# A change to a kernel

A Trainium2 kernel in raw Bass. Each change is traced through the code before it is run; then its result is given, and at the end why.

## The kernel

This version passes the check below. Parts that the changes do not touch are left out, as marked.

~~~python
from contextlib import ExitStack
import numpy as np
import concourse.bass as bass
from concourse import mybir
F32 = mybir.dt.float32
BF16 = mybir.dt.bfloat16
I32 = mybir.dt.int32
U32 = mybir.dt.uint32
ALU = mybir.AluOpType
ACT = mybir.ActivationFunctionType
AX = mybir.AxisListType
P = 128
SELU_ALPHA = 1.6732632423543772
SELU_SCALE = 1.0507009873554805
EPS = 1e-5
TWO_ONES = float(np.array([0x3F803F80], np.uint32).view(np.float32)[0])
# ... lines 17 to 23 stand in the diff
    NB = BINS1 - 1
    HD = D // H
    T = B * L // P
    F = g_wi.shape[1]
    FC = F // P
    E = e_wi.shape[0]
    NG = 4
    TG = T // NG
    GTOK = TG * P
    BG = GTOK // L
# ... lines 34 to 41 stand in the diff
    NC = T * CAND // P
    XWW = 3 * D + 4 * E
    MAXRI = T * CAND // CAP
    assert (L, D, NB, HD, P // CAND, CAP) == (64, P, 32, 8, TG, P)
    st = ExitStack()
    with st:
        def dram(name, shape, dt):
            return nc.dram_tensor(name, shape, dt, kind="Internal").ap()
        def sb(name, shape, dt, where=st):
# ... lines 51 to 57 stand in the diff
        ident_bf = sb("ident_bf", [P, P], BF16)
        lower = sb("lower", [P, P], BF16)
# ... lines 60 to 70 left out
        w_ei = sb("w_ei", [P, E, F], F32)
        w_eo = sb("w_eo", [P, E, FC, D], F32)
# ... lines 73 to 81 left out
        shift = sb("shift", [P, T], F32)
        lnalpha = sb("lnalpha", [P, 1], F32)
# ... lines 84 to 103 stand in the diff
        bin_f = sb("bin_f", [P, 1], F32, ab)
        bin_id = sb("bin_id", [P, 1], F32, ab)
        part_i = sb("part_i", [P, 2], I32, ab)
        jmask = sb("jmask", [P, JB], F32, ab)
        tab = sb("tab", [P, H], F32, ab)
        tab_last = sb("tab_last", [P, H], F32, ab)
# ... lines 110 to 120 left out
        posk = wf[:, 0:T * L * 3].rearrange("p (t k c) -> p t k c", t=T, c=3)
        df = wf2[:, 0:T * L * 3].rearrange("p (t k c) -> p t k c", t=T, c=3)
        d2 = wf[:, T * L * 3:T * L * 4].rearrange("p (t k) -> p t k", t=T)
        rt, sm, near = df[:, :, :, 0], df[:, :, :, 1], df[:, :, :, 2]
        dv = wf2[:, T * L * 3:T * L * 4].rearrange("p (t k) -> p t k", t=T)
        binv = sb("binv", [P, T, L], BF16, ab)
# ... lines 127 to 164 left out
        pair = [st.enter_context(nc.psum_tensor(f"pair{i}", [P, 1024], F32)) for i in range(4)]
        bank = [pair[i // 2][:, 512 * (i % 2):512 * (i % 2) + 512] for i in range(8)]
        SPS = [bank[0], bank[1], bank[2], bank[3]]
        PTP = [bank[4], bank[5]]
        OPS, MPS = bank[6], bank[7]
        YB = [OPS, MPS, PTP[1], OPS]
        NY = len(YB)
        SCB = [PTP[0], SPS[0]]
# ... lines 173 to 194 stand in the diff
            "hr_done", "y_mm", "yb_done", "y3_done", "sc_mm", "xw_done", "eb_mm", "eb_row"))
        mem_mm, mem_ev, y0_done, yr_done, gt1_ev, eo_scaled, g1_zero, vs_done = map(sem, (
            "mem_mm", "mem_ev", "y0_done", "yr_done", "gt1_ev", "eo_scaled", "g1_zero", "vs_done"))
        w3_done, f_done, gb_mm, gb_ready, back_mm, rsum_done, stats_done, rstd_done = map(sem, (
# ... lines 199 to 219 stand in the diff
                n[0] += 1
                ins.then_inc(s, 1)
                eng.wait_ge(s, first + n[0])
# ... lines 223 to 226 left out
        col = lambda v: v.rearrange("(p a) -> p a", a=1)
# ... lines 228 to 233 stand in the diff
            def load_x(g):
                sp.dma_start(X[:, tiles(g), :], xt_dram[:, tiles(g), :]).then_inc(d_x[g], 16)
            def load_cx(g):
                sp.dma_start(CX[:, tiles(g), :], cx_dram[:, tiles(g), :]).then_inc(d_cx[g], 16)
            def load_pos(g):
                for b2 in range(2):
                    src = pos.rearrange("(t b) k c -> b t (k c)", b=2)[b2:b2 + 1, tiles(g)]
                    sp.dma_start(posk[b2 * L:(b2 + 1) * L, tiles(g)].rearrange("p t k c -> p t (k c)"),
                                 src.broadcast_to([L, TG, L * 3])).then_inc(d_pos[g], 16)
            def store_bins(g):
                sp.wait_ge(bins_done, g + 1)
                for b2 in range(2):
                    sp.dma_start(bins_dram[tiles(g), :, :, b2, :].rearrange("t j i m -> (j i) t m"), binv[b2 * L:(b2 + 1) * L, tiles(g), :]
                                 ).then_inc(d_binw[g], 16)
            def spread_bins(t):
                if t % TG == 0:
                    sp.wait_ge(d_binw[t // TG], 32)
                if t >= 4:
# ... lines 252 to 329 stand in the diff
                    sp.dma_start(gbi[:, :], g_bi.rearrange("(c p) -> p c", p=P), allow_slow_non_contiguous=True).then_inc(d_gate, 16)
                    sp.dma_start(gbo_b[:, :], row(g_bo).broadcast_to([P, D])).then_inc(d_gate, 16)
# ... lines 332 to 340 stand in the diff
                sp.wait_ge(x_back[g], outer)
                sp.dma_start(out_dram[:, tiles(g), :], X[:, tiles(g), :]).then_inc(d_out, 16)
            sp.wait_ge(d_out, 16 * NG)
# ... lines 344 to 352 stand in the diff
                pool.wait_ge(xn_done, g + 1)
                nc.gpsimd.tensor_tensor(X[:, tiles(g), :], X[:, tiles(g), :], bo_b[:, :].unsqueeze(1).broadcast_to([P, TG, D]), ALU.add).then_inc(xb_done, 1)
            def differences(g):
                ts = tiles(g)
                pool.wait_ge(d_pos[g], 32)
                nc.gpsimd.tensor_tensor(df[:, ts], posq[:, ts, :].unsqueeze(2).broadcast_to([P, TG, L, 3]), posk[:, ts], ALU.subtract).then_inc(df_done[1], 1)
            def distances(g):
                ts = tiles(g)
# ... lines 361 to 371 stand in the diff
            def last2(g):
                pool.wait_ge(x2r_done, g + 1)
                pool.wait_ge(p1_done, g + 1)
                nc.gpsimd.tensor_tensor(XW[:, tiles(g), 2 * D:3 * D], x2r[:, :, :], XW[:, tiles(g), D:2 * D], ALU.subtract).then_inc(xw_done, 1)
                pool.wait_ge(xw_done, g + 1)
            nc.gpsimd.memset(lnalpha[:, :], float(np.log(SELU_ALPHA))).then_inc(pool_const, 1)
            pool.wait_ge(pool_const, WARM)
            link(nc.gpsimd.memset(half_neg[:, :], -0.5))
            link(nc.gpsimd.memset(ident[:, :], 0.0))
            nc.gpsimd.affine_select(out=ident[:, :], in_=ident[:, :], compare_op=ALU.not_equal, fill=1.0,
                                    base=0, pattern=[[-1, P]], channel_multiplier=1).then_inc(pool_const, 1)
# ... lines 383 to 412 stand in the diff
            link(nc.gpsimd.memset(ones_row[:, :], 1.0))
            link(nc.gpsimd.memset(lower[:, :], 1.0))
            nc.gpsimd.affine_select(out=lower[:, :], in_=lower[:, :], compare_op=ALU.is_gt, fill=0.0,
# ... lines 416 to 439 left out
            link(nc.gpsimd.tensor_tensor(Wr[:, :, :], Wt[:, :, :], w3[0], ALU.subtract))
            link(nc.gpsimd.tensor_copy(w3[1], Wr[:, :, :]))
            nc.gpsimd.tensor_tensor(w3[2], Wr[:, :, :], w3[1], ALU.subtract).then_inc(w3_done, 1)
        @block.scalar
# ... lines 444 to 455 stand in the diff
                act.wait_ge(ct_tr, g + 1)
                if g >= 2:
                    act.wait_ge(k_mm, g - 1)
# ... lines 459 to 469 stand in the diff
                    q = slice(h2 * L, (h2 + 1) * L)
                    nc.scalar.activation(VD[q, BG * g:BG * (g + 1), :, h2 * HD:(h2 + 1) * HD],
                                         (OPS, MPS)[g % 2][q, :].rearrange("p (b c d) -> p b c d", b=BG, c=HP), ACT.Copy).then_inc(v_ev, 1)
            def evac_xt(g):
                act.wait_ge(xt_tr, g + 1)
# ... lines 475 to 534 stand in the diff
            def norm2(g):
                act.wait_ge(shift_done, g + 1)
                for t in range(TG * g, TG * g + TG):
                    last = nc.scalar.activation(XN2[:, t, :], X[:, t, :], ACT.Identity, scale=rstd[:, t:t + 1], bias=shift[:, t:t + 1])
                last.then_inc(n2_done, 1)
            def first_part(g):
                act.wait_ge(n2_done, g + 1)
# ... lines 542 to 626 left out
        def _(dve):
            link, _n = chain(dve, dve_c)
            def statistics(g):
                dve.wait_ge(d_x[g], 16)
                for t in range(TG * g, TG * g + TG):
                    last = nc.vector.bn_stats(stats[:, t, :], X[:, t, :])
                link(last)
                for t in range(TG * g, TG * g + TG):
                    last = nc.vector.bn_aggr(mv[:, t, :], stats[:, t, :])
                link(last)
                nc.vector.tensor_scalar(vare[:, tiles(g)], mv[:, tiles(g), 1], EPS, None, ALU.add).then_inc(stats_ready, 1)
            def normalise(g):
                dve.wait_ge(rstd_done, g + 1)
                if g >= 2:
                    dve.wait_ge(xt_tr, g - 1)
# ... lines 642 to 676 stand in the diff
                    dve.wait_ge(s_mm, t - 1)
                nc.vector.tensor_scalar(OH[:, t % 2, :], BB[:, t % 4, :], bin_id[:, 0:1], None, ALU.is_equal).then_inc(oh_done, 1)
            def after_attention(r, t):
                if r is not None:
                    dve.wait_ge(wo_mm, r + 1)
                    nc.vector.tensor_tensor(X[:, r, :], X[:, r, :], MPS[:, P:2 * P], ALU.add).then_inc(x2_done, 1)
# ... lines 683 to 689 left out
                if t is not None:
# ... lines 691 to 693 left out
                    nc.vector.tensor_tensor(AO[:, t % 2, :].rearrange("p (c h d) -> p c h d", c=HP, h=2),
                                            o[:, :, 0:2 * HD].rearrange("p c (h d) -> p c h d", h=2),
                                            rsum[:, :].rearrange("p (c h) -> p c h", h=2).unsqueeze(3).broadcast_to([P, HP, 2, HD]),
                                            ALU.mult).then_inc(ao_done, 1)
                if r is not None:
                    dve.wait_ge(stats_done, r + 1)
                    nc.vector.bn_aggr(mv[:, r, :], stats[:, r, :]).then_inc(mv2_done, 1)
                    if r % TG == TG - 1:
                        dve.wait_ge(mv2_done, r + 1)
# ... lines 703 to 760 stand in the diff
                dve.wait_ge(s_mm, t + 1)
                rows = pair[t % 2][:, :].rearrange("p (i h k) -> p h i k", i=2, h=H)
                link(nc.vector.reduce_max(mx[:, t % 2], rows, AX.XY))
                if t >= 2:
                    dve.wait_ge(p_tr, 2 * (t - 1))
                nc.vector.tensor_tensor(PR[:, t % 2].rearrange("p h (i k) -> p h i k", i=2), rows,
                                        mx[:, t % 2].unsqueeze(2).unsqueeze(3).broadcast_to([P, H, 2, L // 2]), ALU.subtract).then_inc(sub_done, 1)
# ... lines 768 to 796 left out
            def choose():
                ts = slice(0, T)
# ... lines 799 to 843 left out
            ts = slice(0, T)
# ... lines 845 to 941 left out
        def _(pe):
            mm, tr = nc.tensor.matmul, nc.tensor.transpose
            def ctx_transposes(g):
                pe.wait_ge(d_cx[g], 16)
                if g >= 2:
                    pe.wait_ge(xt_ev, g - 1)
                for u in range(TG):
                    last = tr(PTP[g % 2][:, u * P:(u + 1) * P], CX[:, TG * g + u, :], ident[:, :])
                last.then_inc(ct_tr, 1)
# ... lines 951 to 959 stand in the diff
                for b in range(BG):
                    for h2 in range(2):
                        last = mm((OPS, MPS)[g % 2][h2 * L:(h2 + 1) * L, b * L:(b + 1) * L],
                                  CT[:, g % 2, b * L:(b + 1) * L], wv[:, h2], start=True, stop=True)
                last.then_inc(v_mm, 1)
            def x_transposes(g):
                pe.wait_ge(xn_done, g + 1)
                pe.wait_ge(ct_ev, g + 1)
                for u in range(TG):
                    last = tr(PTP[g % 2][:, u * P:(u + 1) * P], XN[:, g % 2, u, :], ident[:, :])
                last.then_inc(xt_tr, 1)
# ... lines 971 to 1007 stand in the diff
                for i in range(IB):
                    ih, i8_ = i // 8, i % 8
                    o = SPS[two + ih][:, :].rearrange("p (h i j) -> p i h j", h=H, i=8)[:, i8_]
                    for s in range(3):
                        mm(o, OH[:, t % 2, i * P:(i + 1) * P], BD[:, s], start=(i8_ == 0 and s == 0), stop=False, skip_group_check=True)
# ... lines 1013 to 1028 stand in the diff
                for half in range(2):
                    if t >= 1:
                        pe.wait_ge(pt_ev, 2 * (t - 1) + half + 1)
                    else:
                        pe.wait_ge(xt_ev, NG)
# ... lines 1034 to 1049 left out
            def ao_transpose(t):
                pe.wait_ge(ao_done, t + 1)
                if t >= 1:
                    pe.wait_ge(x2_done, t)
                tr(MPS[:, 0:P], AO[:, t % 2, :], ident[:, :]).then_inc(ao_tr, 1)
# ... lines 1055 to 1064 stand in the diff
            def n2_transposes(g):
                pe.wait_ge(n2_done, g + 1)
                if g >= 2:
                    pe.wait_ge(n2_ev, g - 1)
                else:
                    pe.wait_ge(pt_ev, 2 * (T - 1 + g) - 1 + g)
                for u in range(TG):
                    last = tr(PTP[g % 2][:, u * P:(u + 1) * P], XN2[:, TG * g + u, :], ident[:, :])
# ... lines 1073 to 1084 left out
            for t in range(T):
# ... lines 1086 to 1088 left out
                p_transposes(t)
                if t >= 1:
                    ao_transpose(t - 1)
                if t + 2 < T:
                    biases(t + 2)
                if t == T - 2:
                    n2_transposes(0)
                if t == T - 1:
                    hidden(0, 1)
                p_v(t)
                if t >= 1:
                    out_project(t - 1)
                if t + 2 < T:
                    scores(t + 2)
            def gate_correction():
                for c in range(FC):
                    last = mm(OPS[:, 0:D], neg_alpha[:, :], w_go[:, c, :], start=(c == 0), stop=(c == FC - 1))
                last.then_inc(gb_mm, 1)
            def expert_corrections():
# ... lines 1108 to 1154 left out
            with pe.Fori(0, outer) as ro:
# ... lines 1156 to 1160 left out
                def places():
# ... lines 1162 to 1165 left out
                    mm(MPS[:, 0:NC * E].rearrange("p (q e) -> p q e", e=E), lower[:, :], memc[:, :, :], start=False, stop=True,
                       skip_group_check=True).then_inc(slot_mm, 1)
# ... lines 1168 to 1278 left out
~~~

## The check

Each version is built for the chip and then run in the instruction-level simulator with its race detector on. The run must end, and the outputs must be finite and agree with the reference within bounds. A version can fail by a data race, a semaphore race, a deadlock, NaN or inf, wrong values, a read of memory that it has not written, or a refusal by the build. The simulator fills memory that was never written with NaN and refuses most reads of bytes that still belong to an earlier tile. The race detector takes semaphore waits and drains, with what follows from them, as order. Queue order serves between TensorE's matmuls and transposes, except in the row-tile case below; on another engine it does not order a compute instruction's write after an earlier compute instruction's read, whatever the distance. It also counts as data races, when nothing orders them, two engines on one PSUM bank and 32-partition quadrant, reads included; two matmuls from different row tiles of one tiling mode into one bank and quadrant; and two Pool instructions in which different Q7 cores both read or both write the same 16 partitions, the cores being counted from each operand's start partition. A wait on an engine's compute instruction covers its earlier compute instructions. Most reads of SBUF or PSUM bytes last written under another tensor's name are refused, padding included.

## Change 1, to the kernel above

~~~diff
--- before.py
+++ after.py
@@ -17,7 +17,6 @@
 MAX_DIST = 5.0
 CAND = 32
 CAP = 128
-PRODUCTS = [(0, 0), (0, 1), (0, 2), (1, 0), (1, 1), (2, 0)]
 def build(nc, x, ctx_in, pos, Wq, bq, Wk, bk, Wv, bv, Wo, bo, emb, g_wi, g_bi, g_wo, g_bo, e_wi, e_bi, e_wo, e_bo, out):
     B, L, D = x.shape
     BINS1, H = emb.shape
@@ -34,8 +33,9 @@
     JB = P // NB
     IB = L // JB
     HP = H // 2
-    NPR = len(PRODUCTS)
-    KR = 2 * NPR * HD
+    JH = 4
+    RG = H // JH
+    RP = JH * HD
     VW = 2 * HD + 2
     SC = HD ** -0.5
     SLOTS = E * CAP
@@ -51,7 +51,6 @@
             return where.enter_context(nc.sbuf_tensor(name, shape, dt))
         def sem(name):
             return st.enter_context(nc.semaphore(name))
-        part_dram = {s: dram(f"part_dram_{s}", [P, n, B * L], BF16) for s, n in (("q", 3), ("k", 3))}
         bins_dram = dram("bins_dram", [T, JB, IB, 2, L], BF16)
         X = sb("X", [P, T, D], F32)
         ident = sb("ident", [P, P], F32)
@@ -84,20 +83,21 @@
         junk = sb("junk", [P, 1], F32)
         ab = ExitStack()
         posq = sb("posq", [P, T, 3], F32, ab)
+        posT = sb("posT", [T, P * 3], F32, ab)
         CX = XN2
         early = XW[:, :, :].rearrange("p t w -> p (t w)").bitcast(F32)
         XCT = early[:, 0:4 * GTOK].rearrange("p (a n) -> p a n", a=4)
         XN = early[:, 4 * GTOK:6 * GTOK].rearrange("p (a t d) -> p a t d", a=2, t=TG)
         XT, CT = XCT[:, 0:2, :], XCT[:, 2:4, :]
         w_q = sb("w_q", [P, D], F32, ab)
+        w_k = sb("w_k", [P, D], F32, ab)
         w_att = sb("w_att", [P, 4, D], F32, ab)
+        brow = sb("brow", [1, 5, D], F32, ab)
         bcols = sb("bcols", [P, 4], F32, ab)
         bo_b = sb("bo_b", [P, D], F32, ab)
-        KS = sb("KS", [KR, 2, HP, 2, GTOK], BF16, ab)
-        QS = sb("QS", [KR, 2, HP, GTOK], BF16, ab)
-        rest = sb("rest", [P, GTOK], F32, ab)
-        PBUF = {"q": 3, "k": 2}
-        parts = {s: sb(f"parts_{s}", [P, PBUF[s], 3, GTOK], BF16, ab) for s in "qk"}
+        KT = sb("KT", [P, 2, GTOK], F32, ab)
+        KD = sb("KD", [P, NG, JH, GTOK], F32, ab)
+        QT = sb("QT", [P, NG, GTOK], F32, ab)
         VD = sb("VD", [P, B, HP, VW], F32, ab)
         BB = sb("BB", [P, 4, IB * P], BF16, ab)
         OH = sb("OH", [P, 2, IB * P], BF16, ab)
@@ -173,22 +173,22 @@
         BKB = [SPS[1], SPS[2], SPS[3], SPS[0]]
         LGB = [PTP[0], PTP[1], MPS, SPS[0]]
         KQB = {"k": [SPS[0], SPS[1]], "q": [SPS[2], SPS[3]]}
-        d_posq, oh_done, q_parts, k_parts, q_mid, s_mm, pool_c, d_out = map(sem, (
-            "d_posq", "oh_done", "q_parts", "k_parts", "q_mid", "s_mm", "pool_c", "d_out"))
+        d_posq, oh_done, posq_tr, posq_done, bias_tr, perm_done, s_mm, pool_c, d_out = map(sem, (
+            "d_posq", "oh_done", "posq_tr", "posq_done", "bias_tr", "perm_done", "s_mm", "pool_c", "d_out"))
         stats_ready, d_small, xn_done, xb_done, d_wk, d_wv, d_wq, d_tab = map(sem, (
             "stats_ready", "d_small", "xn_done", "xb_done", "d_wk", "d_wv", "d_wq", "d_tab"))
-        ct_tr, k_mm, v_mm, ct_ev, k_hi, v_ev, xt_tr, q_mm = map(sem, (
-            "ct_tr", "k_mm", "v_mm", "ct_ev", "k_hi", "v_ev", "xt_tr", "q_mm"))
-        xt_ev, q_hi, ge_done, d_gate, d_eb, d_ew, ao_tr, wo_mm = map(sem, (
-            "xt_ev", "q_hi", "ge_done", "d_gate", "d_eb", "d_ew", "ao_tr", "wo_mm"))
+        ct_tr, k_mm, v_mm, ct_ev, k_ev, v_ev, xt_tr, q_mm = map(sem, (
+            "ct_tr", "k_mm", "v_mm", "ct_ev", "k_ev", "v_ev", "xt_tr", "q_mm"))
+        xt_ev, q_ev, ge_done, d_gate, d_eb, d_ew, ao_tr, wo_mm = map(sem, (
+            "xt_ev", "q_ev", "ge_done", "d_gate", "d_eb", "d_ew", "ao_tr", "wo_mm"))
         aot_ev, sub_done, exp_done, pv_mm, p_tr, pt_ev, n2_tr, n2_ev = map(sem, (
             "aot_ev", "sub_done", "exp_done", "pv_mm", "p_tr", "pt_ev", "n2_tr", "n2_ev"))
         consts2, h_mm, sg_done, cnt_done, xc_mm, xc_ev, g1_tr, xg_mm = map(sem, (
             "consts2", "h_mm", "sg_done", "cnt_done", "xc_mm", "xc_ev", "g1_tr", "xg_mm"))
-        xg_ev, g2_tr, gt2_ev, eh_mm, se_done, he_done, dve_c, k_r = map(sem, (
-            "xg_ev", "g2_tr", "gt2_ev", "eh_mm", "se_done", "he_done", "dve_c", "k_r"))
-        q_r, x2_done, mv2_done, n2_done, ao_done, lg_mm, lg_ev, rank_mm = map(sem, (
-            "q_r", "x2_done", "mv2_done", "n2_done", "ao_done", "lg_mm", "lg_ev", "rank_mm"))
+        xg_ev, g2_tr, gt2_ev, eh_mm, se_done, he_done, dve_c = map(sem, (
+            "xg_ev", "g2_tr", "gt2_ev", "eh_mm", "se_done", "he_done", "dve_c"))
+        x2_done, mv2_done, n2_done, ao_done, lg_mm, lg_ev, rank_mm = map(sem, (
+            "x2_done", "mv2_done", "n2_done", "ao_done", "lg_mm", "lg_ev", "rank_mm"))
         cnt_half, dve_outer, g1_done, slot_mm, dve_inner, g2_done, ws_mm, wsl_done = map(sem, (
             "cnt_half", "dve_outer", "g1_done", "slot_mm", "dve_inner", "g2_done", "ws_mm", "wsl_done"))
         hr_done, y_mm, yb_done, y3_done, sc_mm, xw_done, eb_mm, eb_row = map(sem, (
@@ -199,21 +199,18 @@
             "w3_done", "f_done", "gb_mm", "gb_ready", "back_mm", "rsum_done", "stats_done", "rstd_done"))
         var2_done, shift_done, p0_done, p1_done, x2r_done, pool_const, dve_const, d_late = map(sem, (
             "var2_done", "shift_done", "p0_done", "p1_done", "x2r_done", "pool_const", "dve_const", "d_late"))
-        WARM, IDENT, PART, KEYS0, KEYS1, VD_ONES, CONSTS = range(1, 8)
-        VD_ZERO, JMASK, BIN_ID, BQ_SCALED, BD_READY, WQ_SCALED = 1, 2, 3, 4, 4 + JB, 5 + JB
+        WARM, IDENT, PART, KEYS, VD_ONES, CONSTS = 1, 2, 3, 4, 8, 9
+        VD_ZERO, BIASES, WQ_SCALED, BD_READY = 1, 2, 3, 3 + JB
         oc3_done = [sem(f"oc3_done{half}") for half in range(2)]
-        sq_done, root_done, rt_done, edge_done, bins_done = map(sem, ("sq_done", "root_done", "rt_done", "edge_done", "bins_done"))
-        df_done, d2_clamped, near_done = ([sem(f"{name}_{who}") for who in ("dve", "pool")] for name in ("df_done", "d2_clamped", "near_done"))
+        sq_done, root_done, bins_done = map(sem, ("sq_done", "root_done", "bins_done"))
+        df_done, d2_done = ([sem(f"{name}_{who}") for who in ("dve", "pool")] for name in ("df_done", "d2_done"))
         by_maker = lambda sems, g: (sems[0], 1) if g == 0 else (sems[1], g)
         d_pos, d_binw = ([sem(f"{name}{g}") for g in range(NG)] for name in ("d_pos", "d_binw"))
         d_cx = [sem(f"d_cx{g}") for g in range(NG)]
         d_x = [sem(f"d_x{g}") for g in range(NG)]
         x_back = [sem(f"x_back{q}") for q in range(NC)]
         d_bb = [sem(f"d_bb{i}") for i in range(4)]
-        d_part = {s: [sem(f"d_{s}part{i}") for i in range(PBUF[s])] for s in "qk"}
-        d_stack = {s: [sem(f"d_{s}stack{i}") for i in range(2)] for s in "qk"}
-        STORES = {"k": 1, "q": 3}
-        STACKS = {"k": 2 * NPR, "q": NPR}
+        d_kd = [sem(f"d_kd{g}") for g in range(NG)]
         def chain(eng, s, first=0):
             n = [0]
             def link(ins):
@@ -228,6 +225,8 @@
         pos_dram = pos.rearrange("b l c -> (b l) c").rearrange("(t p) c -> p t c", p=P)
         row = lambda v: v.rearrange("(a n) -> a n", a=1)
         tiles = lambda g: slice(TG * g, TG * (g + 1))
+        by_head = lambda a: a.rearrange("p (r j d) -> p r j d", r=RG, j=JH)
+        by_turns = lambda a: a.rearrange("p (r d j) -> p r j d", r=RG, j=JH)
         block = st.enter_context(nc.Block())
         @block.sync
         def _(sp):
@@ -252,78 +251,44 @@
                     sp.wait_ge(oh_done, t - 3)
                 sp.dma_start(BB[:, t % 4, :], bins_dram[t].rearrange("j i b m -> j (i b m)").unsqueeze(0).broadcast_to([NB, JB, IB * P])
                              ).then_inc(d_bb[t % 4], 16)
-            def store_keys(g):
-                sp.wait_ge(k_parts, g + 1)
-                now = slice(GTOK * g, GTOK * (g + 1))
-                sp.dma_start(part_dram["k"][:, :, now], parts["k"][:, g % PBUF["k"]]).then_inc(d_part["k"][g % PBUF["k"]], 16)
-            def store_query_part(g, i):
-                sp.wait_ge((q_hi, q_mid, q_parts)[i], g + 1)
-                now = slice(GTOK * g, GTOK * (g + 1))
-                sp.dma_start(part_dram["q"][:, i, now], parts["q"][:, g % PBUF["q"], i, :]).then_inc(d_part["q"][g % PBUF["q"]], 16)
-            def stack_keys(g):
-                sp.wait_ge(d_part["k"][g % PBUF["k"]], 16 * STORES["k"] * (g // PBUF["k"] + 1))
-                if g >= 2:
-                    sp.wait_ge(s_mm, TG * (g - 1))
-                else:
-                    sp.wait_ge(pool_const, KEYS0 + g)
-                now = slice(GTOK * g, GTOK * (g + 1))
-                for h2 in range(2):
-                    for n in range(NPR):
-                        sp.dma_start(KS[h2 * KR // 2 + n:(h2 + 1) * KR // 2:NPR, g % 2, :, h2, :],
-                                     part_dram["k"][:, PRODUCTS[n][1], now].rearrange("(c h d) t -> h d c t", h=2, d=HD)[h2]
-                                     ).then_inc(d_stack["k"][g % 2], 16)
-            def stack_queries(g):
-                sp.wait_ge(d_part["q"][g % PBUF["q"]], 16 * STORES["q"] * (g // PBUF["q"] + 1))
-                if g >= 2:
-                    sp.wait_ge(s_mm, TG * (g - 1))
-                now = slice(GTOK * g, GTOK * (g + 1))
-                for n in range(NPR):
-                    sp.dma_start(QS[n:KR:NPR, g % 2], part_dram["q"][:, PRODUCTS[n][0], now].rearrange("(c r) t -> r c t", c=HP)
-                                 ).then_inc(d_stack["q"][g % 2], 16)
+            def spread_keys(g):
+                sp.wait_ge(k_ev, g + 1)
+                sp.wait_ge(pool_const, KEYS + g)
+                for j in range(JH):
+                    sp.dma_start(KD[j::JH, g, j, :], KT[j::JH, g % 2, :]).then_inc(d_kd[g], 16)
+            def load_expert(e):
+                sp.dma_start(w_ei[:, e, :], e_wi[e]).then_inc(d_ew, 16)
+                sp.dma_start(w_eo[:, e, :, :], e_wo[e].rearrange("(c p) h -> p c h", p=P)).then_inc(d_ew, 16)
+            sp.dma_start(posT[:, :], pos.rearrange("b l c -> (b l c)").rearrange("(t n) -> t n", t=T)).then_inc(d_posq, 16)
+            load_pos(0)
             load_x(0)
-            load_pos(0)
-            sp.dma_start(posq[:, :, :], pos_dram).then_inc(d_posq, 16)
             load_cx(1)
             load_x(1)
             load_cx(2)
             load_x(2)
+            load_pos(1)
             load_cx(3)
             load_x(3)
-            sp.dma_start(bcols[:, 2:3], col(bv)).then_inc(d_late, 16)
+            load_pos(2)
+            load_pos(3)
             sp.dma_start(w_att[:, 3, :], Wo).then_inc(d_late, 16)
             sp.dma_start(bo_b[:, :], row(bo).broadcast_to([P, D])).then_inc(d_late, 16)
-            load_pos(1)
-            load_pos(2)
-            store_keys(0)
-            store_query_part(0, 0)
+            spread_keys(0)
             store_bins(0)
-            stack_keys(0)
-            store_query_part(0, 1)
-            store_query_part(0, 2)
             spread_bins(0)
-            load_pos(3)
-            stack_queries(0)
             spread_bins(1)
-            store_keys(1)
-            for i in range(3):
-                store_query_part(1, i)
+            spread_keys(1)
             spread_bins(2)
-            stack_keys(1)
-            stack_queries(1)
-            store_keys(2)
+            spread_keys(2)
             spread_bins(3)
-            store_keys(3)
-            for g in range(2, NG):
-                for i in range(3):
-                    store_query_part(g, i)
+            spread_keys(3)
             store_bins(1)
             for t in range(4, T):
                 spread_bins(t)
                 if t in (5, 7):
                     store_bins(2 + t // 7)
-                if t in (2 * TG - 1, 3 * TG - 1):
-                    stack_keys((t + 1) // TG)
-                    stack_queries((t + 1) // TG)
+                if t >= T - E:
+                    load_expert(t - (T - E))
                 if t == TG + 2:
                     sp.dma_start(w_gi[:, :], g_wi).then_inc(d_gate, 16)
                     sp.dma_start(w_go[:, :, :], g_wo.rearrange("(c p) h -> p c h", p=P)).then_inc(d_gate, 16)
@@ -332,9 +297,6 @@
                 if t == 2 * TG + 1:
                     sp.dma_start(ebi[:, :, :], e_bi.rearrange("e (c p) -> p e c", p=P), allow_slow_non_contiguous=True).then_inc(d_eb, 16)
                     sp.dma_start(ebo_rows[1:2, :, :], e_bo.rearrange("(a e) h -> a e h", a=1)).then_inc(d_eb, 16)
-            for e in range(E):
-                sp.dma_start(w_ei[:, e, :], e_wi[e]).then_inc(d_ew, 16)
-                sp.dma_start(w_eo[:, e, :, :], e_wo[e].rearrange("(c p) h -> p c h", p=P)).then_inc(d_ew, 16)
             sp.wait_ge(cnt_done, 1)
             outer = sp.value_load(cnt_i[0:1, 0:1], min_val=1, max_val=P // CAND)
             for g in range(NG):
@@ -344,9 +306,9 @@
         @block.gpsimd
         def _(pool):
             link, _n = chain(pool, pool_c)
-            def zero_keys(a):
-                nc.gpsimd.memset(KS[:, a].rearrange("p c h n -> p (c h n)").bitcast(F32), 0.0).then_inc(pool_const, 1)
-                pool.wait_ge(pool_const, KEYS0 + a)
+            def zero_keys(g):
+                nc.gpsimd.memset(KD[:, g].rearrange("p j n -> p (j n)"), 0.0).then_inc(pool_const, 1)
+                pool.wait_ge(pool_const, KEYS + g)
             def inverse_std(g):
                 nc.gpsimd.tensor_tensor(rstd[:, tiles(g)], vare[:, tiles(g)], half_neg[:, :], ALU.pow).then_inc(rstd_done, 1)
             def add_bo(g):
@@ -361,11 +323,7 @@
                 pool.wait_ge(sq_done, g + 1)
                 link(nc.gpsimd.tensor_tensor(d2[:, ts], df[:, ts, :, 0], df[:, ts, :, 1], ALU.add))
                 link(nc.gpsimd.tensor_tensor(d2[:, ts], d2[:, ts], df[:, ts, :, 2], ALU.add))
-                nc.gpsimd.tensor_scalar(d2[:, ts], d2[:, ts], 1e-30, 1e30, ALU.max, ALU.min).then_inc(d2_clamped[1], 1)
-            def edges(g):
-                ts = tiles(g)
-                pool.wait_ge(edge_done, g + 1)
-                nc.gpsimd.tensor_tensor(near[:, ts], sm[:, ts], d2[:, ts], ALU.subtract).then_inc(near_done[1], 1)
+                nc.gpsimd.tensor_scalar(d2[:, ts], d2[:, ts], 1e-30, 1e30, ALU.max, ALU.min).then_inc(d2_done[1], 1)
             def rest2(g):
                 pool.wait_ge(p0_done, g + 1)
                 nc.gpsimd.tensor_tensor(x2r[:, :, :], XN2[:, tiles(g), :], XW[:, tiles(g), 0:D], ALU.subtract).then_inc(x2r_done, 1)
@@ -383,30 +341,28 @@
             pool.wait_ge(pool_const, IDENT)
             nc.gpsimd.iota(part_i[:, 0:1], [[0, 1]], base=0, channel_multiplier=1).then_inc(pool_const, 1)
             pool.wait_ge(pool_const, PART)
-            zero_keys(0)
-            zero_keys(1)
+            for g in range(NG):
+                zero_keys(g)
             pool.wait_ge(dve_const, VD_ZERO)
             link(nc.gpsimd.memset(VD[0:L, :, :, 2 * HD:2 * HD + 1], 1.0))
             nc.gpsimd.memset(VD[L:P, :, :, 2 * HD + 1:VW], 1.0).then_inc(pool_const, 1)
             pool.wait_ge(pool_const, VD_ONES)
-            for g in range(2):
-                pool.wait_ge(stats_ready, g + 1)
-                inverse_std(g)
-            pool.wait_ge(d_posq, 16)
+            pool.wait_ge(stats_ready, 1)
+            inverse_std(0)
+            pool.wait_ge(posq_done, 1)
             differences(1)
+            pool.wait_ge(stats_ready, 2)
+            inverse_std(1)
+            distances(1)
             pool.wait_ge(stats_ready, 3)
             inverse_std(2)
-            distances(1)
             differences(2)
             pool.wait_ge(stats_ready, 4)
             inverse_std(3)
             distances(2)
             differences(3)
-            edges(1)
             distances(3)
-            edges(2)
-            edges(3)
-            pool.wait_ge(d_late, 48)
+            pool.wait_ge(d_late, 32)
             for g in range(NG):
                 add_bo(g)
             nc.gpsimd.memset(neg_alpha[:, :], -SELU_ALPHA)
@@ -444,12 +400,12 @@
         def _(act):
             act.dma_start(CX[:, tiles(0), :], cx_dram[:, tiles(0), :]).then_inc(d_cx[0], 16)
             act.dma_start(w_att[:, 1, :], Wk).then_inc(d_wk, 16)
+            act.dma_start(w_att[:, 0, :], Wq).then_inc(d_wq, 16)
+            for i, v in enumerate((bq, bk, bv)):
+                act.dma_start(brow[:, i, :], row(v)).then_inc(d_small, 16)
+            act.dma_start(w_att[:, 2, :], Wv).then_inc(d_wv, 16)
             act.dma_start(tab[:, :], emb[0:NB, :].unsqueeze(1).broadcast_to([NB, JB, H])).then_inc(d_tab, 16)
             act.dma_start(tab_last[:, :], emb[NB:NB + 1, :].broadcast_to([P, H])).then_inc(d_tab, 16)
-            act.dma_start(w_att[:, 0, :], Wq).then_inc(d_wq, 16)
-            for i, v in enumerate((bq, bk)):
-                act.dma_start(bcols[:, i:i + 1], col(v)).then_inc(d_small, 16)
-            act.dma_start(w_att[:, 2, :], Wv).then_inc(d_wv, 16)
             act.wait_ge(pool_const, WARM)
             nc.scalar.activation(junk[:, :], lnalpha[:, :], ACT.Sqrt)
             def evac_ct(g):
@@ -459,11 +415,11 @@
                     act.wait_ge(v_mm, g - 1)
                 nc.scalar.activation(CT[:, g % 2, :].rearrange("p (b i j) -> p b i j", b=BG, j=JB),
                                      PTP[g % 2][:, :].rearrange("p (b j i) -> p b i j", b=BG, j=JB), ACT.Copy).then_inc(ct_ev, 1)
-            def k_first(g):
+            def evac_k(g):
                 act.wait_ge(k_mm, g + 1)
-                if g >= PBUF["k"]:
-                    act.wait_ge(d_part["k"][g % PBUF["k"]], 16 * STORES["k"] * (g // PBUF["k"]))
-                nc.scalar.activation(parts["k"][:, g % PBUF["k"], 0, :], KQB["k"][g % 2][:, :], ACT.Identity, bias=bcols[:, 1:2]).then_inc(k_hi, 1)
+                if g >= 2:
+                    act.wait_ge(d_kd[g - 2], 16 * JH)
+                nc.scalar.activation(KT[:, g % 2, :], KQB["k"][g % 2][:, :], ACT.Identity, bias=bcols[:, 1:2]).then_inc(k_ev, 1)
             def values(g):
                 act.wait_ge(v_mm, g + 1)
                 for h2 in range(2):
@@ -475,60 +431,56 @@
                 if g >= 2:
                     act.wait_ge(q_mm, g - 1)
                 nc.scalar.activation(XT[:, g % 2, :], PTP[g % 2][:, :], ACT.Copy).then_inc(xt_ev, 1)
-            def q_first(g):
+            def evac_q(g):
                 act.wait_ge(q_mm, g + 1)
-                if g >= PBUF["q"]:
-                    act.wait_ge(d_part["q"][g % PBUF["q"]], 16 * STORES["q"] * (g // PBUF["q"]))
-                nc.scalar.activation(parts["q"][:, g % PBUF["q"], 0, :], KQB["q"][g % 2][:, :], ACT.Identity, bias=bcols[:, 3:4]).then_inc(q_hi, 1)
+                nc.scalar.activation(QT[:, g, :], KQB["q"][g % 2][:, :], ACT.Identity, bias=bcols[:, 3:4]).then_inc(q_ev, 1)
             def square(g):
                 act.wait_ge(*by_maker(df_done, g))
                 nc.scalar.activation(df[:, tiles(g)], df[:, tiles(g)], ACT.Square).then_inc(sq_done, 1)
             def root(g):
-                act.wait_ge(*by_maker(d2_clamped, g))
+                act.wait_ge(*by_maker(d2_done, g))
                 nc.scalar.activation(dv[:, tiles(g)], d2[:, tiles(g)], ACT.Sqrt).then_inc(root_done, 1)
-            def edge(g):
-                act.wait_ge(rt_done, g + 1)
-                nc.scalar.activation(sm[:, tiles(g)], rt[:, tiles(g)], ACT.Square, scale=MAX_DIST / NB).then_inc(edge_done, 1)
+            act.wait_ge(d_wk, 16)
+            nc.scalar.activation(by_turns(w_k[:, :]), by_head(w_att[:, 1, :]), ACT.Copy).then_inc(perm_done, 1)
+            act.wait_ge(d_small, 48)
+            for i in range(2):
+                last = nc.scalar.activation(by_turns(brow[:, 3 + i, :]), by_head(brow[:, i, :]), ACT.Copy)
+            last.then_inc(perm_done, 1)
             evac_ct(0)
             square(0)
-            act.wait_ge(d_small, 32)
-            k_first(0)
+            act.wait_ge(dve_const, BIASES)
+            evac_k(0)
             root(0)
             evac_ct(1)
-            edge(0)
             evac_xt(0)
             act.wait_ge(pool_const, VD_ONES)
             values(0)
-            act.wait_ge(dve_const, BQ_SCALED)
-            q_first(0)
-            k_first(1)
+            evac_k(1)
+            evac_q(0)
+            square(1)
+            evac_ct(2)
             evac_xt(1)
-            square(1)
             values(1)
-            q_first(1)
-            evac_ct(2)
-            k_first(2)
+            evac_k(2)
+            evac_q(1)
             root(1)
-            square(2)
             evac_ct(3)
             evac_xt(2)
-            edge(1)
+            square(2)
             values(2)
-            k_first(3)
+            evac_k(3)
+            evac_q(2)
+            evac_xt(3)
             root(2)
-            q_first(2)
-            evac_xt(3)
-            edge(2)
+            values(3)
+            evac_q(3)
             square(3)
-            values(3)
-            q_first(3)
             root(3)
-            edge(3)
             nc.scalar.activation(junk[:, :], lnalpha[:, :], ACT.Exp)
             def aot(t):
                 act.wait_ge(ao_tr, t + 1)
                 if t == 0:
-                    act.wait_ge(d_late, 48)
+                    act.wait_ge(d_late, 32)
                 if t >= 2:
                     act.wait_ge(wo_mm, t - 1)
                 nc.scalar.activation(AOT[:, t % 2, :], MPS[:, 0:P], ACT.Identity, bias=bcols[:, 2:3]).then_inc(aot_ev, 1)
@@ -642,35 +594,17 @@
                 for t in range(TG * g, TG * g + TG):
                     last = nc.vector.tensor_scalar(XN[:, g % 2, t % TG, :], X[:, t, :], mv[:, t, 0:1], rstd[:, t:t + 1], ALU.subtract, ALU.mult)
                 last.then_inc(xn_done, 1)
-            def nearest(g):
+            def negative_bins(g):
                 ts = tiles(g)
                 dve.wait_ge(root_done, g + 1)
                 link(nc.vector.tensor_scalar(dv[:, ts], dv[:, ts], NB / MAX_DIST, 2.0 ** 23, ALU.mult, ALU.add))
-                nc.vector.tensor_scalar(rt[:, ts], dv[:, ts], -2.0 ** 23, None, ALU.add).then_inc(rt_done, 1)
-            def negative_bins(g):
-                ts = tiles(g)
-                if g == 0:
-                    dve.wait_ge(edge_done, g + 1)
-                    nc.vector.tensor_tensor(near[:, ts], sm[:, ts], d2[:, ts], ALU.subtract).then_inc(near_done[0], 1)
-                dve.wait_ge(*by_maker(near_done, g))
-                nc.vector.scalar_tensor_tensor(out=binv[:, ts, :], in0=near[:, ts], scalar=0.0, in1=rt[:, ts], op0=ALU.is_gt, op1=ALU.subtract).then_inc(bins_done, 1)
+                link(nc.vector.tensor_scalar(rt[:, ts], dv[:, ts], -2.0 ** 23, None, ALU.add))
+                link(nc.vector.scalar_tensor_tensor(out=sm[:, ts], in0=rt[:, ts], scalar=(MAX_DIST / NB) ** 2, in1=rt[:, ts], op0=ALU.mult, op1=ALU.mult))
+                link(nc.vector.tensor_tensor(near[:, ts], sm[:, ts], d2[:, ts], ALU.is_gt))
+                nc.vector.tensor_tensor(binv[:, ts, :], near[:, ts], rt[:, ts], ALU.subtract).then_inc(bins_done, 1)
             def shifts2(g):
                 dve.wait_ge(rstd_done, NG + g + 1)
                 nc.vector.scalar_tensor_tensor(out=shift[:, tiles(g)], in0=mv[:, tiles(g), 0], scalar=-1.0, in1=rstd[:, tiles(g)], op0=ALU.mult, op1=ALU.mult).then_inc(shift_done, 1)
-            def split(s, g):
-                hi, bias, done_r, done = ((k_hi, bcols[:, 1:2], k_r, k_parts), (q_hi, bcols[:, 3:4], q_r, q_parts))[s == "q"]
-                dve.wait_ge(hi, g + 1)
-                p3 = parts[s][:, g % PBUF[s]]
-                nc.vector.scalar_tensor_tensor(out=rest[:, :], in0=KQB[s][g % 2][:, :], scalar=bias, in1=p3[:, 0, :],
-                                               op0=ALU.add, op1=ALU.subtract).then_inc(done_r, 1)
-                dve.wait_ge(done_r, g + 1)
-                if s == "q":
-                    nc.vector.tensor_copy(p3[:, 1, :], rest[:, :]).then_inc(q_mid, 1)
-                    dve.wait_ge(q_mid, g + 1)
-                else:
-                    link(nc.vector.tensor_copy(p3[:, 1, :], rest[:, :]))
-                nc.vector.tensor_tensor(p3[:, 2, :], rest[:, :], p3[:, 1, :], ALU.subtract).then_inc(done, 1)
-                dve.wait_ge(done, g + 1)
             def one_hot(t):
                 dve.wait_ge(d_bb[t % 4], 16 * (t // 4 + 1))
                 if t >= 2:
@@ -703,58 +637,48 @@
                         g = r // TG
                         nc.vector.tensor_scalar(vare[:, tiles(g)], mv[:, tiles(g), 1], EPS, None, ALU.add).then_inc(var2_done, 1)
             nc.vector.memset(VD[:, :, :, :], 0.0).then_inc(dve_const, 1)
+            first = tiles(0)
+            dve.wait_ge(posq_tr, 1)
+            nc.vector.tensor_copy(posq[:, :, :], MPS[:, 0:3 * T].rearrange("p (c t) -> p t c", c=3)).then_inc(posq_done, 1)
+            dve.wait_ge(posq_done, 1)
+            dve.wait_ge(d_pos[0], 32)
+            nc.vector.tensor_tensor(df[:, first], posq[:, first, :].unsqueeze(2).broadcast_to([P, TG, L, 3]), posk[:, first], ALU.subtract).then_inc(df_done[0], 1)
+            dve.wait_ge(bias_tr, 1)
+            link(nc.vector.tensor_copy(bcols[:, 1:3], OPS[:, 1:3]))
+            nc.vector.tensor_scalar(bcols[:, 3:4], OPS[:, 0:1], SC, None, ALU.mult).then_inc(dve_const, 1)
+            statistics(0)
+            dve.wait_ge(sq_done, 1)
+            link(nc.vector.tensor_tensor(d2[:, first], df[:, first, :, 0], df[:, first, :, 1], ALU.add))
+            link(nc.vector.tensor_tensor(d2[:, first], d2[:, first], df[:, first, :, 2], ALU.add))
+            nc.vector.tensor_scalar(d2[:, first], d2[:, first], 1e-30, 1e30, ALU.max, ALU.min).then_inc(d2_done[0], 1)
+            dve.wait_ge(d_wq, 16)
+            nc.vector.tensor_scalar(by_turns(w_q[:, :]), by_head(w_att[:, 0, :]), SC, None, ALU.mult).then_inc(dve_const, 1)
+            normalise(0)
+            negative_bins(0)
+            statistics(1)
             dve.wait_ge(pool_const, IDENT)
-            nc.vector.reduce_sum(jmask[:, :], ident[:, :].rearrange("p (b j) -> p j b", j=JB), AX.X).then_inc(dve_const, 1)
+            link(nc.vector.reduce_sum(jmask[:, :], ident[:, :].rearrange("p (b j) -> p j b", j=JB), AX.X))
             dve.wait_ge(pool_const, PART)
             link(nc.vector.tensor_scalar(part_i[:, 1:2], part_i[:, 0:1], JB.bit_length() - 1, None, ALU.logical_shift_right))
             link(nc.vector.tensor_copy(bin_f[:, :], part_i[:, 1:2]))
-            nc.vector.tensor_scalar(bin_id[:, :], bin_f[:, :], -1.0, None, ALU.mult).then_inc(dve_const, 1)
-            dve.wait_ge(d_small, 32)
-            nc.vector.tensor_scalar(bcols[:, 3:4], bcols[:, 0:1], SC, None, ALU.mult).then_inc(dve_const, 1)
+            link(nc.vector.tensor_scalar(bin_id[:, :], bin_f[:, :], -1.0, None, ALU.mult))
+            normalise(1)
+            statistics(2)
             dve.wait_ge(d_tab, 32)
             link(nc.vector.tensor_tensor(tab[:, :], tab[:, :], tab_last[:, :], ALU.subtract))
             link(nc.vector.tensor_copy(tab_h[:, 0], tab[:, :]))
             link(nc.vector.tensor_tensor(tab_r[:, :], tab[:, :], tab_h[:, 0], ALU.subtract))
             link(nc.vector.tensor_copy(tab_h[:, 1], tab_r[:, :]))
             link(nc.vector.tensor_tensor(tab_h[:, 2], tab_r[:, :], tab_h[:, 1], ALU.subtract))
-            dve.wait_ge(dve_const, BQ_SCALED)
             for j in range(JB):
                 nc.vector.tensor_scalar(BD[:, :, :, j], tab_h[:, :, :], jmask[:, j:j + 1], None, ALU.mult).then_inc(dve_const, 1)
-            first = tiles(0)
-            statistics(0)
-            dve.wait_ge(d_pos[0], 32)
-            dve.wait_ge(d_posq, 16)
-            nc.vector.tensor_tensor(df[:, first], posq[:, first, :].unsqueeze(2).broadcast_to([P, TG, L, 3]), posk[:, first], ALU.subtract).then_inc(df_done[0], 1)
-            dve.wait_ge(d_wq, 16)
-            nc.vector.tensor_scalar(w_q[:, :], w_att[:, 0, :], SC, None, ALU.mult).then_inc(dve_const, 1)
-            normalise(0)
-            dve.wait_ge(sq_done, 1)
-            link(nc.vector.tensor_tensor(d2[:, first], df[:, first, :, 0], df[:, first, :, 1], ALU.add))
-            link(nc.vector.tensor_tensor(d2[:, first], d2[:, first], df[:, first, :, 2], ALU.add))
-            nc.vector.tensor_scalar(d2[:, first], d2[:, first], 1e-30, 1e30, ALU.max, ALU.min).then_inc(d2_clamped[0], 1)
-            split("k", 0)
-            nearest(0)
-            statistics(1)
-            negative_bins(0)
-            normalise(1)
-            split("q", 0)
-            split("k", 1)
-            statistics(2)
             normalise(2)
-            split("q", 1)
-            split("k", 2)
-            nearest(1)
             statistics(3)
+            normalise(3)
             one_hot(0)
-            normalise(3)
-            negative_bins(1)
-            split("k", 3)
-            nearest(2)
-            split("q", 2)
             one_hot(1)
-            negative_bins(2)
-            split("q", 3)
-            nearest(3)
+            for g in range(1, NG - 1):
+                negative_bins(g)
             for t in range(T):
                 if t >= 2 and (t - 2) % TG == 0:
                     dve.wait_ge(xb_done, (t - 2) // TG + 1)
@@ -951,9 +875,13 @@
             def project_k(g):
                 pe.wait_ge(ct_ev, g + 1)
                 if g >= 2:
-                    pe.wait_ge(k_r, g - 1)
-                mm(KQB["k"][g % 2][:, :], w_att[:, 1, :], CT[:, g % 2, :], start=True, stop=True).then_inc(k_mm, 1)
+                    pe.wait_ge(k_ev, g - 1)
+                mm(KQB["k"][g % 2][:, :], w_k[:, :], CT[:, g % 2, :], start=True, stop=True).then_inc(k_mm, 1)
             def project_v(g):
+                if g == 0:
+                    pe.wait_ge(dve_const, BIASES)
+                if g == 1:
+                    pe.wait_ge(posq_done, 1)
                 if g >= 2:
                     pe.wait_ge(v_ev, 2 * (g - 1))
                 wv = w_att[:, 2, :].rearrange("p (c h d) -> p h c d", h=2, d=HD)
@@ -971,37 +899,46 @@
             def project_q(g):
                 pe.wait_ge(xt_ev, g + 1)
                 if g >= 2:
-                    pe.wait_ge(q_r, g - 1)
+                    pe.wait_ge(q_ev, g - 1)
                 mm(KQB["q"][g % 2][:, :], w_q[:, :], XT[:, g % 2, :], start=True, stop=True).then_inc(q_mm, 1)
             pe.wait_ge(pool_const, IDENT)
+            pe.wait_ge(d_posq, 16)
+            for c in range(3):
+                last = tr(MPS[:, c * T:(c + 1) * T], posT[:, c::3], ident[0:T, 0:T])
+            last.then_inc(posq_tr, 1)
             ctx_transposes(0)
+            pe.wait_ge(perm_done, 2)
+            for i in range(3):
+                last = tr(OPS[:, i:i + 1], brow[:, (3, 4, 2)[i], :], ident[0:1, 0:1])
+            last.then_inc(bias_tr, 1)
             ctx_transposes(1)
-            pe.wait_ge(d_wk, 16)
+            pe.wait_ge(perm_done, 1)
             project_k(0)
-            x_transposes(0)
             pe.wait_ge(d_wv, 16)
             project_v(0)
             project_k(1)
-            x_transposes(1)
+            x_transposes(0)
             pe.wait_ge(dve_const, WQ_SCALED)
             project_q(0)
+            ctx_transposes(2)
             project_v(1)
-            ctx_transposes(2)
+            x_transposes(1)
+            project_k(2)
             project_q(1)
-            project_k(2)
             ctx_transposes(3)
             project_v(2)
+            x_transposes(2)
             project_k(3)
-            x_transposes(2)
-            project_v(3)
             project_q(2)
             x_transposes(3)
+            project_v(3)
+            project_q(3)
             def biases(t):
                 two = 2 * (t % 2)
                 if t == 0:
                     pe.wait_ge(dve_const, BD_READY)
                 if t < 2:
-                    pe.wait_ge((k_r, q_r)[t], NG)
+                    pe.wait_ge((k_ev, q_ev)[t], NG)
                 else:
                     pe.wait_ge(sub_done, t - 1)
                 pe.wait_ge(oh_done, t + 1)
@@ -1013,16 +950,15 @@
             def scores(t):
                 g, two = t // TG, 2 * (t % 2)
                 if t % TG == 0:
-                    for s in "qk":
-                        pe.wait_ge(d_stack[s][g % 2], 16 * STACKS[s] * (g // 2 + 1))
-                for c in range(HP):
-                    for ih in range(2):
+                    pe.wait_ge(d_kd[g], 16 * JH)
+                    pe.wait_ge(q_ev, g + 1)
+                for turn in range(2):
+                    for r in range(RG):
+                        ih, rows = (r + turn) % 2, slice(r * RP, (r + 1) * RP)
                         for b2 in range(2):
                             q0 = (t % TG) * P + b2 * L
-                            last = mm(SPS[two + ih][b2 * L:(b2 + 1) * L, c * L:(c + 1) * L],
-                                      QS[:, g % 2, c, q0:q0 + L],
-                                      KS[:, g % 2, c, :, q0 + ih * (L // 2):q0 + (ih + 1) * (L // 2)],
-                                      start=False, stop=True, skip_group_check=True)
+                            last = mm(SPS[two + ih][b2 * L:(b2 + 1) * L, r * P:(r + 1) * P], QT[rows, g, q0:q0 + L],
+                                      KD[rows, g, :, q0 + ih * (L // 2):q0 + (ih + 1) * (L // 2)], start=False, stop=True, skip_group_check=True)
                 last.then_inc(s_mm, 1)
             def p_transposes(t):
                 pe.wait_ge(exp_done, t + 1)
@@ -1055,10 +991,9 @@
             def out_project(t):
                 pe.wait_ge(aot_ev, t + 1)
                 if t == 0:
-                    pe.wait_ge(d_late, 48)
+                    pe.wait_ge(d_late, 32)
                 mm(MPS[:, P:2 * P], AOT[:, t % 2, :], w_att[:, 3, :], start=True, stop=True).then_inc(wo_mm, 1)
             biases(0)
-            project_q(3)
             scores(0)
             biases(1)
             scores(1)
~~~

### Trace

1. Hunks in order.
- `PRODUCTS`, `NPR`, `KR`, `part_dram` go; `JH = 4`, `RG`, `RP` come.
- SBUF: `posT`, `w_k`, `brow`, `KT`, `KD`, `QT` (fp32) replace `KS`, `QS`, `rest`, `parts`.
- Semaphores: new `posq_tr`, `posq_done`, `bias_tr`, `perm_done`, `k_ev`, `q_ev`, `d2_done`, `d_kd`; new levels for `pool_const` and `dve_const`.
- `by_head`, `by_turns` views.
- SP: `spread_keys`, `load_expert` inside the loop, new load order, one `d_late` DMA fewer.
- Pool: `zero_keys` on `KD`, `edges` removed, reorder, `d_late` 32.
- ACT: bias rows into `brow`, permuting copies, `evac_k`, `evac_q`, new order.
- DVE: `negative_bins` fused, `split` removed, `posq` from MPS, `bcols` from OPS.
- PE: transposes into MPS and OPS, new projection order, `scores` in row tiles.

2. Numbers. The asserts give L=64, D=128, HD=8, so H=16, HP=8, RG=4, RP=32, JB=4, IB=16, TG=4, T=16, GTOK=512, B=32, BG=8.

3. Semaphore totals. `pool_const`: WARM 1, IDENT 2, PART 3, four `zero_keys` give 4..7 = `KEYS + g`, then 8 = VD_ONES; CONSTS 9 follows, as it followed VD_ONES before. `dve_const`: memset 1, biases 2, `w_q` 3, four `BD` writes reach 7 = `3 + JB`. `d_late`: two DMAs, 32. `d_small`: three, 48. `d_kd[g]`: four, 64 = `16 * JH`. `d_ew` still receives 2E DMAs provided E ≤ 12, since t runs from 4; the `e23` part of the shape is not printed, so E is unknown. The printed counts agree.

4. Space. Removed per partition: `KS` 2·8·2·512·2 = 32768 B, `QS` 16384, `rest` 2048, `parts` 9216 + 6144. Added: `KD` 32768, `KT` 4096, `QT` 8192, `posT` 1536, `w_k` 512, `brow` 2560. The total shrinks by about 16 KiB.

5. `posq`. `posT[t, p*3+c]` is transposed per c into `MPS[:, c*16:(c+1)*16]`; the DVE copy follows `posq_tr`. The next MPS write is `project_v(1)`, held by `pe.wait_ge(posq_done, 1)`. Pool reads `posq` after `pool.wait_ge(posq_done, 1)`.

6. Biases. ACT permutes rows 0 and 1 into rows 3 and 4 after `d_small` 48; PE waits `perm_done` 2, which also covers the `w_k` copy, and transposes rows (3, 4, 2) into OPS columns 0..2: bq, bk, bv. DVE takes columns 1:3 to `bcols[:, 1:3]` and column 0 times SC to `bcols[:, 3]`. `project_v(0)` rewrites OPS after `dve_const` ≥ BIASES. The memset that gives level 1 precedes on the same engine and is followed by `wait_ge(posq_done, 1)`, so level 2 is unambiguous. ACT reads `bcols` after its own BIASES wait.

7. Layout. `by_turns` puts head (r, j), dim d at row r·32 + d·4 + j for both `w_k` and `w_q`. `KD[j::4, g, j]` receives `KT[j::4]`, the rest is zero, so the product over 32 rows for slot j sums d over head 4r + j. Output columns `r*128 + j*32 + key` match `(h i j)` with h = 4r + j and 32 keys per head in bank `ih`. The values line up with `biases` and the softmax view.

8. PTP reuse. PE order: ctx0, ctx1, xt0, ctx2, xt1, ctx3, xt2, xt3. xt(g) waits `ct_ev` g+1; ctx2 waits `xt_ev` 1; ctx3 waits `xt_ev` 2. xt2 writes PTP[0] after `ct_ev` 3, xt3 PTP[1] after `ct_ev` 4. Each bank is drained before it is refilled.

9. Cycle search. ACT order: ct0, square0, k0, root0, ct1, xt0, values0, k1, q0, square1, ct2, xt1, values1, k2, q1, root1, ct3. `evac_xt(0)` needs `normalise(0)`, which needs `rstd_done` 1 from Pool after `stats_ready` 1; DVE reaches it after `sq_done` 1, given by square0 earlier. `evac_k(2)` waits `d_kd[0]`, issued by SP after `k_ev` 1. `evac_k(3)` waits `d_kd[1]`: SP first passes `store_bins(0)`, needing `bins_done` 1, which needs root0. `spread_keys(2)` and (3) precede `store_bins(1)`, and `one_hot(0)`, `one_hot(1)` need only `spread_bins(0)`, (1). `normalise(2)` needs `rstd_done` 3: Pool passes `distances(1)`, needing square1, which ACT reaches after q0. `normalise(3)` needs `distances(2)`? No: `inverse_std(3)` precedes it. No cycle appears. `negative_bins(3)` is not in the printed loop `range(1, NG - 1)`; the lines 768 to 796 that may hold it are left out.

10. KT and K/Q banks. `evac_k(g)` rewrites `KT[:, g % 2]` after `d_kd[g-2]` 64. `project_k(2)` rewrites SPS[0] after `k_ev` 1; `biases(0)` waits `k_ev` 4, `biases(1)` waits `q_ev` 4. `project_q(3)` now precedes `biases(0)`, and `scores` waits `q_ev` g+1. Those orders hold.

11. `negative_bins`. All five steps are linked; `sm`, `rt`, `near` overwrite `df`, whose readers on Pool finished before `d2_done`, hence before `root_done`.

12. `scores`: the new matmuls contract over 32 partitions, `rows = slice(r*32, (r+1)*32)`. The Trainium skill, "TensorE: Matmul & The Clock Gate", states that the row tile follows the operands' start partition, so r = 0..3 are four different row tiles. The output has 64 partitions from b2·64, that is quadrants {0,1} or {2,3}. Trip t=0 (two=0):
- turn 0: r=0 → SPS[0], r=1 → SPS[1], r=2 → SPS[0], r=3 → SPS[1], each with b2 = 0, 1.
- turn 1: r=0 → SPS[1], r=1 → SPS[0], r=2 → SPS[1], r=3 → SPS[0].

Does anything order r=0 and r=2 in turn 0? Both write SPS[0], partitions 0..63, columns 0..127 against 256..383. The only waits, `d_kd[g]` and `q_ev`, stand before the loop; the only increment is `last.then_inc(s_mm, 1)` after it. The seam between turns is tighter: r=3 of turn 0 and r=0 of turn 1 both write SPS[1], two instructions apart for equal b2. The alternation by `(r + turn) % 2` separates neighbours only; with two banks and four row tiles each bank and quadrant gets all four.

13. Do disjoint columns or queue order excuse it? The check grants queue order between TensorE instructions except across row tiles, and names two matmuls from different row tiles of one tiling mode into one bank and quadrant as a race. The Trainium skill, "PSUM — Partial Sum Buffer", says that different row tiles cannot use one bank at the same time, that software has to synchronise them, and that a different address in the same bank and quadrant still collides. All sixteen matmuls share the 32-row, 64-column mode. The former version used one operand of KR rows from partition 0, a single row tile. The conflict repeats for t=7 (SPS[2], SPS[3]) and t=15.

14. Legality. Operand starts 0/32/64/96 and output starts 0/64 are among the tile positions that the tensor page lists. For partition-stepped DMA sides (`j::JH`), dim 0 carries the step; for one-column fp32 transposes the Trainium skill does not say, so a refusal remains possible but is not shown.

15. Weighing. Counts, layout, buffer reuse and ordering close in steps 3 to 11. A build refusal from step 14 would come first but rests on nothing printed. The unsynchronised row-tile writes of step 12 occur on every schedule, at `scores(0)`, third row tile. The forecast is a data race on PSUM bank SPS[0].

Verdict before the run: it fails with a data race (chance of passing: 10 in 100).

### Result

The version failed with a data race.

~~~text
PsumBankConflict: PSUM bank conflict (core 0): PE WRITE(pair0) and the earlier PE WRITE(pair0) both use PSUM bank 0, partitions 0-31, and nothing orders them: the earlier instruction is PE instruction #159 and engine PE is only synchronized with PE instructions through #93. PSUM collision: two Tensor Engine matmuls from different row tiles (stationary operands at SBUF partitions 0 and 64, tiling mode 32x64) write the same PSUM bank quadrant (partitions 0-63 and 0-63) without ordering. The PE array runs different row tiles of one tiling mode concurrently; on trn2 this is NRT error 1004 (PSUM_COLLISION) at 4 or more fp32 columns per matmul and silently wrong sums at 1-2 columns.
Prior Instruction I-1903 :  PE Matmult wait:S[q_ev]>=1 out=[dt.float32@pair0_set:[[1024, 64], [1, 128]]] in=[dt.float32@KD_set:[[8192, 32], [512, 4], [1, 32]], dt.float32@QT_set:[[2048, 32], [1, 64]]] start_tensor_calc=False stop_tensor_calc=True tile_size=(32, 64) tile_position=(0, 0) 
Current Instruction I-1907 :  PE Matmult out=[dt.float32@pair0_set+256:[[1024, 64], [1, 128]]] in=[dt.float32@KD_set+524288:[[8192, 32], [512, 4], [1, 32]], dt.float32@QT_set+131072:[[2048, 32], [1, 64]]] start_tensor_calc=False stop_tensor_calc=True tile_size=(32, 64) tile_position=(64, 0) 
~~~

## Trying a fix

Steps 12 and 13 found it: I-1903 (#159, r=0, SBUF partition 0) and I-1907 (r=2, partition 64), mode 32x64, both write pair0's bank 0, partitions 0-63. A repair can wait for each pair of row tiles before its banks are reused, including across the turns.

~~~diff
--- before.py
+++ after.py
@@ -212,4 +212,5 @@
         d_bb = [sem(f"d_bb{i}") for i in range(4)]
         d_kd = [sem(f"d_kd{g}") for g in range(NG)]
+        row_mm = sem("row_mm")
         def chain(eng, s, first=0):
             n = [0]
@@ -956,8 +957,13 @@
                     for r in range(RG):
                         ih, rows = (r + turn) % 2, slice(r * RP, (r + 1) * RP)
+                        step = (RG * turn + r) // 2
+                        if r % 2 == 0 and step > 0:
+                            pe.wait_ge(row_mm, (RG - 1) * t + step)
                         for b2 in range(2):
                             q0 = (t % TG) * P + b2 * L
                             last = mm(SPS[two + ih][b2 * L:(b2 + 1) * L, r * P:(r + 1) * P], QT[rows, g, q0:q0 + L],
                                       KD[rows, g, :, q0 + ih * (L // 2):q0 + (ih + 1) * (L // 2)], start=False, stop=True, skip_group_check=True)
+                        if r % 2 == 1 and step < RG - 1:
+                            last.then_inc(row_mm, 1)
                 last.then_inc(s_mm, 1)
             def p_transposes(t):
~~~

Each trip now has four pairs of row tiles. A pair uses two different banks, and the next starts only after `row_mm` confirms the previous one. Three increments per trip make the levels `3t + 1` to `3t + 3`; `scores` runs in order of t, and the final increment stays on `s_mm`. One semaphore is added while the change removes more. The remaining risk is a later fault that the first hid, likely in left-out code. Chance of passing: 84 in 100.

The patched version passed the check.

The pass confirms the cause and that the patch cures the fault: the pairs within a trip are now ordered, the seam between the turns included. The patched version was not run on a chip. The change itself stays whole. Between pairs TensorE now waits for its own matmuls. The printed code shows no other place to mend.

## Why change 1 failed

The rule that decides is in the Trainium skill, "PSUM — Partial Sum Buffer": matmuls from different row tiles must not write one bank and quadrant at once, and software has to order them. Before the change, `QS` and `KS` were read from partition 0, a single row tile, so queue order was enough.

The fault would reach a chip too: that page reports error 1004 from 4 fp32 columns per matmul, and these write 128.

The trace in hindsight. Steps 12 and 13 decided it, naming the reported pair.

Step 3 cites "the `e23` part of the shape"; the name holds `a23d23`, with no `e23`. Step 11 says "All five steps are linked"; four carry `link`, the fifth increments `bins_done`. Its "readers on Pool" holds for g ≥ 1; for g=0 they are on DVE.

The result settles step 14's doubt about a refusal, since the kernel built. The conflict at the seam between the turns was not reached in the failing run; the patched version orders it with a `row_mm` wait. Step 3 (E) and step 9 (`negative_bins(3)`) left questions open that turn on unprinted lines; the patched version passed with those lines unchanged.

To carry over. When a change slices matmul operands at different start partitions, list the row tile, PSUM bank and quadrant of every matmul between two waits. Any two different row tiles of one tiling mode that share a bank and quadrant need a semaphore wait or a drain between them, even if their columns are disjoint and they are not neighbours.
